# A change to a kernel

A Trainium2 kernel in raw Bass. Each change is traced through the code before it is run; then its result is given, and at the end why.

## The inputs

From the reference program:

~~~python
kernel_name = 'mk_sandwich_d2_jaxref_r8_2efd0b'
~~~

The reference program's inputs, by name, type and shape:

~~~text
L0_attn_x: float32 [8, 256, 128]
L0_attn_Wq: float32 [128, 128]
L0_attn_bq: float32 [128]
L0_attn_Wk: float32 [128, 128]
L0_attn_bk: float32 [128]
L0_attn_Wv: float32 [128, 128]
L0_attn_bv: float32 [128]
L0_attn_Wo: float32 [128, 128]
L0_attn_bo: float32 [128]
L0_attn_J_attn: float32 [16, 8, 8]
L0_attn_lambda_attn: float32 []
L0_ffn_wg: float32 [64, 128]
L0_ffn_shared_w1: float32 [768, 128]
L0_ffn_shared_w2: float32 [128, 384]
L0_ffn_expert_w1: float32 [64, 768, 128]
L0_ffn_expert_w2: float32 [64, 128, 384]
L1_attn_ln_g: float32 [128]
L1_attn_ln_b: float32 [128]
L1_attn_sq_w: float32 [128, 128]
L1_attn_sq_b: float32 [128]
L1_attn_srw_w: float32 [128, 128]
L1_attn_srw_b: float32 [128]
L1_attn_res_scale: float32 [1]
L1_attn_in_proj_w: float32 [128, 512]
L1_attn_conv_w: float32 [256, 4]
L1_attn_conv_b: float32 [256]
L1_attn_x_proj_w: float32 [256, 40]
L1_attn_dt_w: float32 [8, 256]
L1_attn_dt_b: float32 [256]
L1_attn_A_log: float32 [256, 16]
L1_attn_D: float32 [256]
L1_attn_out_proj_w: float32 [256, 128]
L1_ffn_router_w: float32 [128, 8]
L1_ffn_up_w: float32 [7, 128, 512]
L1_ffn_gate_w: float32 [7, 128, 512]
L1_ffn_down_w: float32 [7, 512, 128]
L1_ffn_shared_up_w: float32 [128, 512]
L1_ffn_shared_gate_w: float32 [128, 512]
L1_ffn_shared_down_w: float32 [512, 128]
~~~

## The kernel

This version passes the check below. Parts that the changes do not touch are left out, as marked.

~~~python
from contextlib import ExitStack, contextmanager
import concourse.bass as bass
from concourse import mybir
F32 = mybir.dt.float32
BF16 = mybir.dt.bfloat16
I32 = mybir.dt.int32
ALU = mybir.AluOpType
ACT = mybir.ActivationFunctionType
AX = mybir.AxisListType
P = 128
NB, S, E = 8, 256, 128
TOK = NB * S
NT = TOK // P
TPB = S // P
CH = 512
NCH = TOK // CH
# ... lines 17 to 21 left out
    def sem(name):
        taken.append(nc.alloc_semaphore(prefix + name))
        return taken[-1]
# ... lines 25 to 28 left out
    def __init__(self, eng, sem, passes=None):
        self.eng, self.sem, self.n, self.passes = eng, sem, 0, passes
# ... lines 31 to 38 left out
    def then(self, ins):
        self(ins)
        self.wait()
# ... lines 42 to 72 left out
        at = slice(c * TPC, (c + 1) * TPC)
# ... lines 74 to 96 left out
def attention(nc, io, X, ident, results):
    with ExitStack() as ctx:
        def sb(name, shape, dt=F32):
            return ctx.enter_context(nc.sbuf_tensor(name, shape, dt))
        def psum(name, shape, dt=F32):
            return ctx.enter_context(nc.psum_tensor(name, shape, dt))
        sem = ctx.enter_context(semaphores(nc, "a_"))
# ... lines 104 to 220 left out
            def one(b, s):
                for hh in range(2):
                    u = 2 * b + hh
                    if not isinstance(u, int) or u + 3 < UNITS:
                        stack(b + 1 + hh, 1 - hh, (s + 1 + hh) % 2)
                    if not isinstance(u, int) or u + 1 < UNITS:
                        max_row(u + 1, 1 - hh, (2 * s + hh + 1) % SLOTS)
                    if hh == 0 and (not isinstance(b, int) or b + 2 < NB):
                        bounce_out(b + 2, s)
                for n in range(per_batch):
                    sp.dma_start(cleared_rows[bass.ds(per_batch * b + n, 1)].rearrange("n p x -> (n p) x"), zero[:]
                                 ).then_inc(cleared, 16)
# ... lines 233 to 301 left out
            def one(b, s):
                for hh in range(2):
                    u = 2 * b + hh
                    first = isinstance(u, int) and u == 0
                    for h in range(HU):
                        act.wait_ge(cols_psum, u * HU + h + 1)
                        if not first:
                            act.wait_ge(pv_done, 2 * u - 1 + h // 4)
                        act.activation(PT[:, h], ps2[h % 2][:], ACT.Exp).then_inc(exp_ready, 1)
                        if h == 3 and not first:
                            evacuate(u - 1, 1 - hh)
                        if h == 7 and hh == 0 and not (isinstance(b, int) and b == 0):
                            transposed(b - 1)
# ... lines 315 to 365 left out
            def one(b, s):
                for hh in range(2):
                    u = 2 * b + hh
                    fixed = isinstance(u, int)
                    step.n = first + u * 3
                    for h in range(HU):
                        if not fixed or u + 2 < UNITS:
                            maxima(u + 2, hh, h)
                        if h == 0 and (not fixed or u + 1 < UNITS):
                            split_max(u + 1, 1 - hh)
                        if h == 6 and hh == 1 and (not fixed or b > 0):
                            project(b - 1)
                        if h == 5 and (not fixed or u > 0):
                            normalise(u - 1, 1 - hh)
# ... lines 380 to 475 left out
            def one(b, s, turn):
                for hh in range(2):
                    u, q = 2 * b + hh, 2 * s + hh
                    fixed = isinstance(u, int)
                    pe.wait_ge(max_rows[q], 16 * PARTS * (turn + 1))
                    pe.wait_ge(vb_ready, b + 1)
                    for h in range(HU):
                        by_columns(u, q, h)
                        if not fixed or u + 2 < UNITS:
                            by_rows(u + 2, (q + 2) % SLOTS, turn + s, h)
                        if h == 0 and (not fixed or u + 1 < UNITS):
                            if hh == 0 and (not fixed or b > 1):
                                pe.wait_ge(y_ready, b - 1)
                            if hh == 1 and (not fixed or b > 0):
                                pe.wait_ge(oT_ready, b)
                            max_transposed(u + 1, 1 - hh)
                        if h == 1 and (not fixed or u > 0):
                            pv(u - 1, 1 - hh, s if hh else 1 - s, 1)
                        if h == 4 and hh == 1 and (not fixed or b > 0):
                            if not fixed or u + 1 < UNITS:
                                pe.wait_ge(maxT_ready, u + 2)
                            project(b - 1)
                        if h == 4 and (not fixed or u > 0):
                            to_rows(u - 1, 1 - hh)
                        if h == 5:
                            pv(u, hh, s, 0)
                        if h == 6 and hh == 0 and (not fixed or b > 0):
                            pe.wait_ge(maxT_ready, u + 2)
                            o_transposed(b - 1)
# ... lines 505 to 515 left out
NE, TOPK, CAP, FF = 64, 8, 160, 384
FT = FF // P
GE = 4
NG = NE // GE
# ... lines 520 to 529 left out
def load_group(eng, io, g, W1, W2, loaded):
    eng.dma_start(W1[:], io["w1T"][bass.ds(g, 1)].rearrange("g h e f -> (g h) e f")).then_inc(loaded, 16)
    eng.dma_start(W2[:], io["w2T"][bass.ds(g, 1)].rearrange("g p e j h -> (g p) e j h")).then_inc(loaded, 16)
def route(nc, io, X, ident, rows, slots, tab, ST, W1, W2):
    with ExitStack() as ctx:
        def sb(name, shape, dt=F32):
            return ctx.enter_context(nc.sbuf_tensor("r_" + name, shape, dt))
        def psum(name, shape, dt=F32):
            return ctx.enter_context(nc.psum_tensor("r_" + name, shape, dt))
        sem = ctx.enter_context(semaphores(nc, "r_"))
# ... lines 540 to 547 left out
        one = sb("one", [P, 1])
# ... lines 549 to 552 left out
        early = sb("early", [P, CAP])
# ... lines 554 to 573 left out
        weights_ready, rows_out = sem("weights_ready"), sem("rows_out")
        up_psum, silu_ready, gated, down_psum, down_read = (
            sem("up_psum"), sem("silu_ready"), sem("gated"), sem("down_psum"), sem("down_read"))
# ... lines 577 to 580 left out
        def _(sp):
# ... lines 582 to 588 left out
            sp.dma_start(out[:, :, 0:E], Hn[:]).then_inc(rows_out, 16)
            sp.wait_ge(weights_ready, 1)
            sp.dma_start(out[:, :, E:ROWW], Wt[:]).then_inc(rows_out, 16)
# ... lines 592 to 595 left out
            sp.wait_ge(rows_out, 32)
# ... lines 597 to 599 left out
        def _(pool):
# ... lines 601 to 606 left out
            for n in range(NCH * FT):
# ... lines 608 to 611 left out
                pool.tensor_tensor(act_in[:, c % 2, j, :], silu[:, n % 2], linear[:, n % 2], ALU.mult
                                   ).then_inc(gated, 1)
            pool.wait_ge(picked, 1)
            step.then(pool.tensor_tensor(Wt[:], G[:], M[:], ALU.mult))
            pool.tensor_tensor(Wt[:], Wt[:], per_row(small[:, 2], NE), ALU.mult).then_inc(weights_ready, 1)
        @block.scalar
        def _(act):
            for c in range(NCH):
                act.wait_ge(hT_psum, c + 1)
                act.activation(hT[:, c * CH:(c + 1) * CH], pt[c % 2][:], ACT.Copy).then_inc(hT_ready, 1)
            act.wait_ge(centred, 1)
            act.activation(R[:], G[:], ACT.Exp).then_inc(exp_ready, 1)
            for c in range(NCH):
                for j in range(FT):
                    n = c * FT + j
                    act.wait_ge(up_psum, n + 1)
                    if n > 1:
                        act.wait_ge(gated, n - 1)
                    act.activation(silu[:, n % 2], pairs[n % 2][0][:], ACT.Silu)
                    act.activation(linear[:, n % 2], pairs[n % 2][1][:], ACT.Copy).then_inc(silu_ready, 1)
                act.wait_ge(down_psum, c + 1)
                act.activation(ST[:, c * CH:(c + 1) * CH], pd[:], ACT.Copy).then_inc(down_read, 1)
        @block.vector
        def _(dve):
# ... lines 636 to 660 left out
            v.tensor_tensor(key[:].rearrange("p j h e -> p h j e"), C[:].rearrange("p (h j) e -> p h j e", h=2),
                            M[:].rearrange("p (h j) e -> p h j e", h=2), ALU.mult).then_inc(key_ready, 1)
            dve.wait_ge(keyT_psum, 1)
            step.then(v.tensor_copy(keyT[:], pl[:].rearrange(flat)))
            halves = [keyT[:, i * (TOK // 4):(i + 1) * (TOK // 4)] for i in range(2)]
            behind = late[:, SHIFT:]
            first = step.n
            with dve.Fori(0, ROUNDS) as i:
                done = first + 6 * i
                dve.wait_ge(dve_step, done - 2)
                dve.sem_inc(dve_passes, 1)
                step(v.max(m8[0][:], halves[0]))
                dve.wait_ge(dve_step, done)
                dve.sem_inc(dve_passes, 1)
                step(v.max(m8[1][:], halves[1]))
                dve.wait_ge(dve_step, done + 1)
                step(v.tensor_copy(early[:, bass.ds(8 * i, 8)], m8[0][:]))
                step(v.match_replace(halves[0], m8[0][:], halves[0], 0.0))
                dve.wait_ge(dve_step, done + 2)
# ... lines 680 to 711 left out
        def _(pe):
# ... lines 713 to 724 left out
            for c in range(NCH):
# ... lines 726 to 740 left out
                pe.wait_ge(gated, (c + 1) * FT)
# ... lines 742 to 748 left out
            pe.transpose(pd[:, 0:NSLOT // P], flat_slots[:], ident[0:NSLOT // P, 0:NSLOT // P]).then_inc(slots_psum, 1)
def experts(nc, io, ident, rows, results, tab, W1, W2):
    with ExitStack() as ctx:
        def sb(name, shape, dt=F32):
            return ctx.enter_context(nc.sbuf_tensor("e_" + name, shape, dt))
        def psum(name, shape, dt=F32):
            return ctx.enter_context(nc.psum_tensor("e_" + name, shape, dt))
        sem = ctx.enter_context(semaphores(nc, "e_"))
# ... lines 757 to 775 left out
        up_psum, silu_ready, gated, down_psum, down_ready = (
            sem("up_psum"), sem("silu_ready"), sem("gated"), sem("down_psum"), sem("down_ready"))
# ... lines 778 to 824 left out
            def one(g, s, k):
                ahead = not isinstance(g, int) or g + lead < NG
                if ahead:
                    gather(g + lead, (s + lead) % SLOTS_G, k + (s + lead) // SLOTS_G, 2 * g + lead)
                scatter(g, s, k, 2 * g + lead + 1 if ahead else g + NG)
# ... lines 830 to 833 left out
        def _(act):
            def turned(g, s):
                act.wait_ge(in_psum, g + 1)
                act.activation(GT[s % 2][:], pt[:, 0:GC].rearrange("p c r -> p (c r)"), ACT.Copy).then_inc(in_ready, 1)
            def silus(g, e, first):
                n = GE * g + e
                act.wait_ge(up_psum, n + 1)
                if not (first and e < 2):
                    act.wait_ge(gated, n - 1)
                act.activation(silu[:, e % 2], px2[e % 2][:], ACT.Silu).then_inc(silu_ready, 1)
            def downs(g, j, first):
# ... lines 845 to 847 left out
                act.activation(D_[:, 2 * j * CAP:(2 * j + 2) * CAP], pd[j][:].rearrange("p e c -> p (e c)"),
                               ACT.Copy).then_inc(down_ready, 1)
            turned(0, 0)
            silus(0, 0, True)
            def one(g, s, k):
                first, last = isinstance(g, int) and g == 0, isinstance(g, int) and g == NG - 1
                for e in range(GE):
                    if not (last and e == 3):
                        silus(g if e < 3 else g + 1, (e + 1) % GE, first and e < 3)
                    if e == 2 and not last:
                        turned(g + 1, s + 1)
                    if e == 2:
                        downs(g, 0, first)
                downs(g, 1, first)
            groups(act, one)
        @block.vector
        def _(dve):
            v = dve
            dve.wait_ge(own_ready, 16)
            def gate(g, e, first):
# ... lines 868 to 871 left out
                v.tensor_tensor(A[:, e % 2], px1[e % 2][:], silu[:, e % 2], ALU.mult).then_inc(gated, 1)
# ... lines 873 to 878 left out
            def weigh(g, s, k):
                dve.wait_ge(gathered[s], 16 * GC * (k + 1))
                v.tensor_tensor(wsel[:], G[s][:, :, bass.ds(E + GE * g, GE)], own[:], ALU.mult).then_inc(dve_step, 1)
                dve.wait_ge(dve_step, g + 1)
                v.tensor_reduce(wrow[s % 2][:], wsel[:], AX.X, ALU.add).then_inc(weighed, 1)
            weigh(0, 0, 0)
            gate(0, 0, True)
            def one(g, s, k):
                first, last = isinstance(g, int) and g == 0, isinstance(g, int) and g == NG - 1
                for e in range(GE):
                    if not (last and e == 3):
                        gate(g if e < 3 else g + 1, (e + 1) % GE, first and e < 3)
                    if e == 1 and not first:
                        finish(g - 1, (s - 1) % SLOTS_G, k if s else k - 1)
                    if e == 2 and not last:
                        weigh(g + 1, (s + 1) % SLOTS_G, k + (s + 1) // SLOTS_G)
# ... lines 895 to 897 left out
        def _(pe):
# ... lines 899 to 903 left out
            def up(g, s, k, e, first):
# ... lines 905 to 909 left out
                if not (first and e < 2):
                    pe.wait_ge(gated, n - 1)
# ... lines 912 to 919 left out
            def down(g, slot, e, first):
                n = GE * g + e
                pe.wait_ge(gated, n + 1)
# ... lines 923 to 935 left out
            def one(g, s, k):
                first, last = isinstance(g, int) and g == 0, isinstance(g, int) and g == NG - 1
                after = (s + 1) % SLOTS_G, k + (s + 1) // SLOTS_G
                for e in range(GE):
                    if not (last and e == 3):
                        if e < 3:
                            up(g, s, k, e + 1, first)
                        else:
                            up(g + 1, *after, 0, False)
                    if e == 2 and not last:
                        if not first:
                            pe.wait_ge(out_ready, g)
                        turn(g + 1, *after)
                    if e == 1 and not first:
                        pe.wait_ge(in_ready, g + 1)
                        turn_out(g - 1)
                    down(g, s % 2, e, first)
            groups(pe, one)
            turn_out(NG - 1)
def combine(nc, io, X, ident, results, ST):
    with ExitStack() as ctx:
        def sb(name, shape, dt=F32):
            return ctx.enter_context(nc.sbuf_tensor("c_" + name, shape, dt))
        sem = ctx.enter_context(semaphores(nc, "c_"))
# ... lines 960 to 990 left out
        def _(act):
            for c in range(NCH):
                act.wait_ge(summed, c + 1)
                act.activation(Y[:, c * TPC:(c + 1) * TPC], ps[c][:], ACT.Copy).then_inc(sums_read, 1)
        @block.vector
        def _(dve):
# ... lines 997 to 999 left out
            for c in range(NCH):
                for t in range(c * TPC + 1, (c + 1) * TPC, 2):
                    dve.wait_ge(loaded[t], 16)
                    step(dve.tensor_reduce(odd[:, t // 2, :], Z[:, t].rearrange("p k e -> p e k"), AX.X, ALU.add))
# ... lines 1004 to 1006 left out
                step.then(dve.tensor_tensor(tiles[:, :, 1], tiles[:, :, 1],
                                            odd[:, c * TPC // 2:(c + 1) * TPC // 2], ALU.add))
                norms.statistics(dve, step, 0, c, Y)
                if c:
                    residual(c - 1)
            residual(NCH - 1)
# ... lines 1013 to 1023 stand in the diff
        def psum(name, shape, dt=F32):
            return ctx.enter_context(nc.psum_tensor("m_" + name, shape, dt))
        sem = ctx.enter_context(semaphores(nc, "m_"))
# ... lines 1027 to 1031 left out
        wx = sb("wx", [P, DH, BCR + DR])
# ... lines 1033 to 1035 left out
        alog = sb("alog", [P, DH, DS])
        expA, negA = sb("expa", [P, DH, DS]), sb("nega", [P, DH, DS])
        pick = sb("pick", [BCR, 2 * DS], BF16)
        pickf = sb("pickf", [BCR, 2 * DS])
        diagD = sb("diagd", [P, DH, P])
        gT = sb("gt", [P, NCH, CH])
        hP = sb("hp", [P, NB, PAD + S])
        U, SZ, delta, du = (sb(n, [P, DH, TOK]) for n in ("u", "sz", "delta", "du"))
        dtT = sb("dtT", [DR, TOK])
# ... lines 1045 to 1063 stand in the diff
        padded, taps_ready = sem("padded"), sem("taps_ready")
        conv_ready = sem("conv_ready")
        u_psum, u_ready, z_psum, z_ready = sem("u_psum"), sem("u_ready"), sem("z_psum"), sem("z_ready")
        dbc_psum, dt_ready, bc_read, bc_ready = sem("dbc_psum"), sem("dt_ready"), sem("bc_read"), sem("bc_ready")
        dl_psum, dl_read, e_ready, ln_ready, delta_ready = (
            sem("dl_psum"), sem("dl_read"), sem("e_ready"), sem("ln_ready"), sem("delta_ready"))
# ... lines 1070 to 1076 stand in the diff
        srw_psum, g_ready, tok_psum, tok_read = sem("srw_psum"), sem("g_ready"), sem("tok_psum"), sem("tok_read")
# ... lines 1078 to 1091 stand in the diff
                    u(c)
                if 0 < c <= NCH:
                    dbc(c - 1)
# ... lines 1095 to 1097 left out
        def _(sp):
            for dst, src in ((sq, "sq_w"), (srw, "srw_w"), (win, "in_proj_w"), (wdt, "dt_w"), (pickf, "pick")):
# ... lines 1100 to 1103 left out
            sp.dma_start(wconv[:], io["conv_wT"][:, 0:P].unsqueeze(0).to_broadcast([P, DC, P])).then_inc(loaded, 16)
            sp.dma_start(taps[:], io["conv_w"][P:DI]).then_inc(loaded, 16)
            for n in ("g", "b", "sq_b", "srw_b"):
                sp.dma_start(col(n), io["m_" + n].unsqueeze(1)).then_inc(loaded, 16)
            sp.dma_start(col("scale"), io["res_scale"].unsqueeze(1).to_broadcast([P, 1])).then_inc(loaded, 16)
            for n in ("conv_b", "dt_b", "D"):
# ... lines 1110 to 1123 stand in the diff
            for h in range(DH):
                pool.tensor_scalar(diagD[:, h], ident[:], col("D", h), 1.0, ALU.mult, ALU.mult).then_inc(diag_ready, 1)
            pool.wait_ge(expA_ready, 1)
            pool.tensor_scalar(negA[:], expA[:], -1.0, 1.0, ALU.mult, ALU.mult).then_inc(negA_ready, 1)
            def delta_u(c):
# ... lines 1129 to 1152 stand in the diff
            step = Steps(act, act_step)
            act.wait_ge(loaded, 16 * NLOAD)
            step.then(act.activation(pick[:], pickf[:], ACT.Copy))
            for c in range(NCH):
                act.wait_ge(hT_psum, c + 1)
                act.activation(gT[:, c], bank[c % 2], ACT.Identity, bias=col("b"), scale=col("g")
                               ).then_inc(gT_ready, 1)
            def u(c):
                at = slice(c * CH, (c + 1) * CH)
                act.wait_ge(u_psum, DH * c + 1)
# ... lines 1163 to 1171 stand in the diff
                at = slice(c * CH, (c + 1) * CH)
                for h in range(DH):
                    act.wait_ge(dl_psum, DH * c + h + 1)
                    act.activation(delta[:, h, at], bank[2 + h], ACT.Identity, bias=col("dt_b", h)
                                   ).then_inc(act_step, 1)
                    act.activation(du[:, h, at], bank[2 + h], ACT.Abs, bias=col("dt_b", h)).then_inc(dl_read, 1)
            over_chunks(u, dt, dl)
            act.wait_ge(dl_read, DH * NCH)
            for c in range(NCH):
                at = slice(c * CH, (c + 1) * CH)
                act.activation(du[:, :, at], du[:, :, at], ACT.Exp, scale=-1.0).then_inc(e_ready, 1)
# ... lines 1183 to 1219 stand in the diff
        @block.vector
        def _(dve):
            v = dve
# ... lines 1223 to 1232 left out
            for c in range(NCH):
                dve.wait_ge(sq_psum, c + 1)
                dve.wait_ge(padded, 1)
                v.scalar_tensor_tensor(hP[:, 2 * c:2 * c + 2, PAD:PAD + S],
                                       bank[2 + c % 2].rearrange("p (b t) -> p b t", t=S), col("sq_b"),
                                       gT[:, c].rearrange("p (b t) -> p b t", t=S), ALU.add, ALU.add
                                       ).then_inc(hP_ready, 1)
            def convolve(c):
                dve.wait_ge(u_psum, DH * (c + 1))
# ... lines 1242 to 1248 stand in the diff
                    x = v.scalar_tensor_tensor(u[:, :, back:], raw[:, :, 0:S - back], taps[:, k:k + 1],
                                               u[:, :, back:], ALU.mult, ALU.add)
                    if k < DC - 2:
                        step.then(x)
                x.then_inc(conv_ready, 1)
            def b_and_c(c):
# ... lines 1255 to 1260 stand in the diff
                step(v.tensor_copy(BC[32:64, at], rest[32:64, :]))
                step.then(v.tensor_copy(tmp[64:96, :], rest[64:96, :]))
# ... lines 1263 to 1269 stand in the diff
                step.then(v.tensor_scalar(lost[c], du[:, :, at], 1.0, -1.0, ALU.add, ALU.add))
                step.then(v.tensor_tensor(lost[c], du[:, :, at], lost[c], ALU.subtract))
# ... lines 1272 to 1307 stand in the diff
                                       ALU.add, ALU.mult).then_inc(g_ready, 1)
            gate(0)
            for c in range(NCH):
                if c + 1 < NCH:
                    gate(c + 1)
                at = slice(c * TPC, (c + 1) * TPC)
                dve.wait_ge(tok_psum, c + 1)
                v.scalar_tensor_tensor(N2[:, at], bank[c].rearrange("p (t e) -> p t e", e=E), col("scale"), N1[:, at],
                                       ALU.mult, ALU.add).then_inc(tok_read, 1)
# ... lines 1317 to 1322 left out
        def _(pe):
# ... lines 1324 to 1332 left out
            for c in range(NCH):
# ... lines 1334 to 1338 left out
                pe.matmul(bank[2 + c % 2], sq[:], gT[:, c], start=True, stop=True).then_inc(sq_psum, 1)
            pe.wait_ge(taps_ready, 1)
            def u(c):
                pe.wait_ge(hP_ready, c + 1)
                first, second = (bank[4 + 2 * (c % 2) + j].rearrange("p (b t) -> p b t", t=S) for j in range(DH))
                if c > 1:
                    pe.wait_ge(u_ready, DH * (c - 2) + 1)
# ... lines 1346 to 1353 left out
            def dbc(c):
                pe.wait_ge(u_ready, DH * (c + 1))
# ... lines 1356 to 1371 left out
            pe.wait_ge(u_ready, DH * NCH)
            for i in range(DH * NCH):
                c, h = i // DH, i % DH
                if i > 3:
                    pe.wait_ge(z_ready, i - 3)
                pe.matmul(bank[4 + i % 4].rearrange("p (b t) -> p b t", t=S), win[:, DI + h * P:DI + (h + 1) * P],
                          hP[:, 2 * c:2 * c + 2, PAD:PAD + S], start=True, stop=True).then_inc(z_psum, 1)
            pe.wait_ge(bc_ready, NCH)
# ... lines 1380 to 1425 stand in the diff
                                  start=(h == 0), stop=(h == DH - 1))
                m.then_inc(out_psum, 1)
            def turn_back(c):
                pe.wait_ge(g_ready, c + 1)
                for j in range(TPC):
                    t = c * TPC + j
                    m = pe.transpose(bank[c][:, j * P:(j + 1) * P], U[:, 0, t * P:(t + 1) * P], ident[:])
                m.then_inc(tok_psum, 1)
            project(0)
            for c in range(NCH):
# ... lines 1436 to 1438 left out
                pe.matmul(bank[4 + c], srw[:], gT[:, c], start=True, stop=True).then_inc(srw_psum, 1)
# ... lines 1440 to 1446 left out
TILES = NT + NR
NROW = TILES * P
ALPHA = 2.0
def switch(nc, io, X, ident, xs, ys, out):
    with ExitStack() as ctx:
        def sb(name, shape, dt=F32):
            return ctx.enter_context(nc.sbuf_tensor("s_" + name, shape, dt))
        def psum(name, shape, dt=F32):
            return ctx.enter_context(nc.psum_tensor("s_" + name, shape, dt))
        sem = ctx.enter_context(semaphores(nc, "s_"))
# ... lines 1457 to 1490 left out
        px, py = px_[:, 0:P], py_[:, 0:E]
# ... lines 1492 to 1514 left out
        def _(sp):
# ... lines 1516 to 1526 left out
            def load(j, s):
                sp.dma_start(xt[s][:], src[bass.ds(j, 1)].rearrange("t p c -> (t p) c")).then_inc(x_in[s], 16)
            def store(j, s):
                sp.wait_ge(y_ready, j + 1)
                sp.dma_start(dst[bass.ds(j, 1)].rearrange("t p c -> (t p) c"), yt[s][:]).then_inc(y_out[s], 16)
# ... lines 1532 to 1538 left out
            done = (TILES - 4) // 4 * 4
# ... lines 1540 to 1586 left out
        def _(act):
            for c in range(NCH):
                act.wait_ge(hT_psum, c + 1)
                act.activation(hT[:, c * CH:(c + 1) * CH], pu[c % 2][:], ACT.Copy).then_inc(hT_ready, 1)
            act.wait_ge(centred, 1)
            act.activation(pr[1][:], pr[0][:], ACT.Exp).then_inc(exp_ready, 1)
            def shared_silu(c, half):
                for j in range(half * RT // 2, (half + 1) * RT // 2):
# ... lines 1595 to 1598 left out
                    act.activation(sgate[:, n % 2], pg[n % 2][:], ACT.Silu).then_inc(sh_silu, 1)
            def shared_read(c):
                act.wait_ge(sd_psum, c + 1)
                act.activation(ST[:, c * CH:(c + 1) * CH], pr_[:], ACT.Copy).then_inc(sd_read, 1)
# ... lines 1603 to 1610 left out
            def turned(j, s):
# ... lines 1612 to 1614 left out
                act.activation(xT[s][:], px, ACT.Copy).then_inc(xT_ready, 1)
            def silu(j, s):
# ... lines 1617 to 1619 left out
                act.activation(gl[s][:], pg[s][:], ACT.Silu).then_inc(silu_ready, 1)
            def hidden_turned(j, s):
# ... lines 1622 to 1624 left out
                act.activation(hidT[s][:], ph[:], ACT.Copy).then_inc(hT2_ready, 1)
# ... lines 1626 to 1628 left out
            def one(j, s):
                if not (isinstance(j, int) and j >= TILES - 2):
                    turned(j + 2, s)
                if not (isinstance(j, int) and j >= TILES - 1):
                    silu(j + 1, 1 - s)
                hidden_turned(j, s)
# ... lines 1635 to 1637 left out
        def _(dve):
# ... lines 1639 to 1684 left out
            def shared(c):
                for j in range(RT):
# ... lines 1687 to 1690 left out
                    v.tensor_tensor(sact[:, c % 2, j], sgate[:, n % 2], pu[n % 2][:], ALU.mult).then_inc(sh_gated, 1)
# ... lines 1692 to 1738 left out
        def _(pe):
# ... lines 1740 to 1789 left out
            def turn(j, s4, k4):
# ... lines 1791 to 1793 left out
                pe.transpose(px, xt[s4][:, 0:E], ident[:]).then_inc(xT_psum, 1)
# ... lines 1795 to 1822 left out
            def one(j, s4, k4):
                last = isinstance(j, int)
                if not (last and j >= TILES - 2):
                    turn(j + 2, (s4 + 2) % 4, k4 + (s4 + 2) // 4)
                if not (last and j >= TILES - 1):
                    up(j + 1, (s4 + 1) % 2)
                if not (last and j == 0):
                    down(j - 1, (s4 + 1) % 2)
                hidden(j, s4 % 2)
# ... lines 1832 to 1853 left out
def sandwich(nc, io, out):
    rows = nc.dram_tensor("expert_rows", (TOK, ROWW), F32, kind="Internal").ap()
    results = nc.dram_tensor("pick_results", (NZ, E), F32, kind="Internal").ap()
# ... lines 1857 to 1862 stand in the diff
        attention(nc, io, X, ident, results)
        with ExitStack() as ffn:
            ST = ffn.enter_context(nc.sbuf_tensor("shared_T", [P, TOK], F32))
            tab = ffn.enter_context(nc.sbuf_tensor("row_table", [P, NG, 2, GC], I32))
            W1 = [ffn.enter_context(nc.sbuf_tensor(f"w1_{i}", [P, GE, 2 * FF], F32)) for i in range(2)]
            W2 = [ffn.enter_context(nc.sbuf_tensor(f"w2_{i}", [P, GE, FT, E], F32)) for i in range(2)]
# ... lines 1869 to 1875 stand in the diff
    import concourse.bacc as bacc
    from concourse.bass_utils import run_bass_kernel_spmd
# ... lines 1878 to 1895 left out
    pick = np.zeros((3 * bc_rows, bc_rows), np.float32)
# ... lines 1897 to 1917 left out
    io, fed = {}, {}
    for name, array in arrays.items():
        fed[f"in_{name}_dram"] = np.ascontiguousarray(array)
        io[name] = nc.dram_tensor(f"in_{name}_dram", array.shape, mybir.dt.from_np(array.dtype),
                                  kind="ExternalInput").ap()
# ... lines 1923 to 1926 left out
~~~

## The check

Each version is built for the chip and then run in the instruction-level simulator with its race detector on. The run must end, and the outputs must be finite and agree with the reference within bounds. A version can fail by a data race, a semaphore race, a deadlock, NaN or inf, wrong values, a read of memory that it has not written, or a refusal by the build. The simulator fills memory that was never written with NaN and refuses most reads of bytes that still belong to an earlier tile.

## Change 1, to the kernel above

~~~diff
--- before.py
+++ after.py
@@ -1013,11 +1013,12 @@
 DI, DS, DR, DC = 256, 16, 8, 4
 DH = DI // P
 PAD = DC - 1
-TH = TOK // 2
-HB = TH // S
-HCH = TH // CH
+UN = NCH * DS
+BG = 4
+BRING = 4
+HRING = 3
 BCR = 3 * 2 * DS
-def mamba(nc, io, X, ident):
+def mamba(nc, io, X, ident, brows):
     with ExitStack() as ctx:
         def sb(name, shape, dt=F32):
             return ctx.enter_context(nc.sbuf_tensor("m_" + name, shape, dt))
@@ -1045,19 +1046,21 @@
         BC = sb("bc", [BCR, TOK], BF16)
         rest = sb("rest", [BCR, CH])
         tmp = sb("tmp", [BCR, CH], BF16)
-        Bn, Cn = ([sb(f"{n}{i}", [P, TH]) for i in range(2)] for n in ("bn", "cn"))
-        dA = [[sb(f"da{i}{h}", [P, HB, S]) for h in range(DH)] for i in range(2)]
-        dBu = [[sb(f"dbu{i}{h}", [P, TH]) for h in range(DH)] for i in range(2)]
-        hst = [sb(f"h{h}", [P, TH]) for h in range(DH)]
-        hC = [[sb(f"hc{i}{h}", [P, TH]) for h in range(DH)] for i in range(2)]
-        acc = [psum(f"acc{i}", [P, CH]) for i in range(4)]
-        pB, pC = psum("pb", [P, TH]), psum("pc", [P, TH])
-        bank = [x[:] for x in acc] + [x[:, c * CH:(c + 1) * CH] for x in (pB, pC) for c in range(HCH)]
+        Brow = sb("brow", [DS, TOK])
+        Bs = [sb(f"bs{i}", [P, BG, CH]) for i in range(BRING)]
+        dBu = [sb(f"dbu{i}", [P, DH, CH]) for i in range(2)]
+        hst = [sb(f"h{i}", [P, DH, CH]) for i in range(2)]
+        hC = [sb(f"hc{i}", [P, DH, CH]) for i in range(HRING)]
+        spare = [sb(f"spare{i}", [P, DH, CH]) for i in range(2)]
+        logs = (hC[0][:], hC[1][:], gT[:, 0:DH], gT[:, DH:2 * DH])
+        acc = [psum(f"acc{h}", [P, CH]) for h in range(DH)]
+        pC = [psum(f"pc{i}", [P, CH]) for i in range(2)]
+        dA = [psum(f"da{i}", [P, DH, 2, S]) for i in range(2)]
+        bank = ([x[:] for x in (*acc, *pC)]
+                + [x[:, h].rearrange("p b t -> p (b t)") for x in dA for h in range(DH)])
         vecs = {"g": 0, "b": 1, "sq_b": 2, "srw_b": 3, "scale": 4, "conv_b": 6, "dt_b": 8, "D": 10}
         def col(name, i=0):
             return vec[:, vecs[name] + i:vecs[name] + i + 1]
-        def halves(x):
-            return x.rearrange("p (h t) -> p h t", h=DH)
         loaded = sem("loaded")
         norms, n1_ready, n2_ready, x_done = Norms(sb, sem, 3), sem("n1_ready"), sem("n2_ready"), sem("x_done")
         hT_psum, gT_ready, sq_psum, hP_ready = sem("hT_psum"), sem("gT_ready"), sem("sq_psum"), sem("hP_ready")
@@ -1070,7 +1073,7 @@
         du_ready, diag_ready, expA_ready, dA_zero = (
             sem("du_ready"), sem("diag_ready"), sem("expA_ready"), sem("dA_zero"))
         negA_ready = sem("negA_ready")
-        b_psum, c_psum, b_ready, c_ready = sem("b_psum"), sem("c_psum"), sem("b_ready"), sem("c_ready")
+        c_psum, rows_ready, rows_out, b_loaded = sem("c_psum"), sem("rows_ready"), sem("rows_out"), sem("b_loaded")
         dA_ready, dBu_ready, h_ready, hC_ready, hC_used = (
             sem("dA_ready"), sem("dBu_ready"), sem("h_ready"), sem("hC_ready"), sem("hC_used"))
         y_gated, out_psum, out_ready = sem("y_gated"), sem("out_psum"), sem("out_ready")
@@ -1078,14 +1081,9 @@
         dve_step, pool_step, act_step = sem("dve_step"), sem("pool_step"), sem("act_step")
         block = ctx.enter_context(nc.Block())
         NLOAD = 21
-        def over_states(eng, one):
-            one(0, 0)
-            one(1, 1)
-            with eng.Fori(1, DS // 2 - 1) as i:
-                for s in range(2):
-                    one(2 * i + s, s)
-            one(DS - 2, 0)
-            one(DS - 1, 1)
+        def units():
+            for m in range(UN):
+                yield m, m // DS, m % DS, m % 2
         def over_chunks(u, dbc, dl):
             for c in range(NCH + 2):
                 if c < NCH:
@@ -1110,14 +1108,28 @@
                 for h in range(DH):
                     sp.dma_start(col(n, h), io["m_" + n][h * P:(h + 1) * P].unsqueeze(1)).then_inc(loaded, 16)
             sp.wait_ge(loaded, 16 * NLOAD)
+            def rows_to_dram(c):
+                sp.wait_ge(rows_ready, c + 1)
+                sp.dma_start(brows[:, c * CH:(c + 1) * CH], Brow[:, c * CH:(c + 1) * CH]).then_inc(rows_out, 16)
+            def spread(p):
+                c, g = p // (DS // BG), p % (DS // BG)
+                sp.wait_ge(rows_out, 16 * (c + 1))
+                if p >= BRING:
+                    sp.wait_ge(dBu_ready, BG * (p - BRING + 1))
+                sp.dma_start(Bs[p % BRING][:], brows[g * BG:(g + 1) * BG, c * CH:(c + 1) * CH].unsqueeze(0)
+                             .to_broadcast([P, BG, CH])).then_inc(b_loaded, 16)
+            rows_to_dram(0)
+            for p in range(BRING):
+                spread(p)
+            for c in range(1, NCH):
+                rows_to_dram(c)
+            for p in range(BRING, UN // BG):
+                spread(p)
         @block.gpsimd
         def _(pool):
             step = Steps(pool, pool_step)
             norms.prepare(pool)
             pool.memset(hP[:, :, 0:PAD], 0.0).then_inc(padded, 1)
-            for i in range(2):
-                for h in range(DH):
-                    pool.memset(dA[i][h][:, :, 0:1], 0.0).then_inc(dA_zero, 1)
             norms.roots(pool, step, 0)
             norms.roots(pool, step, 1)
             pool.wait_ge(loaded, 16 * NLOAD)
@@ -1129,24 +1141,18 @@
                 pool.wait_ge(delta_ready, c + 1)
                 at = slice(c * CH, (c + 1) * CH)
                 pool.tensor_tensor(du[:, :, at], delta[:, :, at], U[:, :, at], ALU.mult).then_inc(du_ready, 1)
-            for c in range(HCH):
-                delta_u(c)
-            pool.wait_ge(du_ready, HCH)
-            for hf in range(2):
-                def one(n, s):
-                    m = hf * DS + n
-                    for h in range(DH):
-                        k = m * DH + h
-                        pool.wait_ge(b_ready, m + 1)
-                        if not (isinstance(m, int) and m < 2):
-                            pool.wait_ge(h_ready, k - 2 * DH + 1)
-                        pool.tensor_tensor(dBu[s][h][:], du[:, h, hf * TH:(hf + 1) * TH], Bn[s][:], ALU.mult
-                                           ).then_inc(dBu_ready, 1)
-                    if hf == 0 and isinstance(n, int) and n == 0:
-                        for c in range(HCH, NCH):
-                            delta_u(c)
-                        pool.wait_ge(du_ready, NCH)
-                over_states(pool, one)
+            delta_u(0)
+            for m, c, n, s in units():
+                if n == 0:
+                    if c + 1 < NCH:
+                        delta_u(c + 1)
+                    pool.wait_ge(du_ready, c + 1)
+                if m % BG == 0:
+                    pool.wait_ge(b_loaded, 16 * (m // BG + 1))
+                if m > 1:
+                    pool.wait_ge(h_ready, m - 1)
+                row = Bs[m // BG % BRING][:, m % BG, :].unsqueeze(1).to_broadcast([P, DH, CH])
+                pool.tensor_tensor(dBu[s][:], du[:, :, c * CH:(c + 1) * CH], row, ALU.mult).then_inc(dBu_ready, 1)
             norms.roots(pool, step, 2)
         @block.scalar
         def _(act):
@@ -1163,9 +1169,10 @@
                 act.activation(U[:, 0, at], bank[4 + 2 * (c % 2)], ACT.Silu, bias=col("conv_b", 0)
                                ).then_inc(u_ready, 1)
                 act.wait_ge(conv_ready, c + 1)
-                act.activation(U[:, 1, at], dBu[0][c % 2][:, 0:CH], ACT.Silu).then_inc(u_ready, 1)
+                act.activation(U[:, 1, at], dBu[0][:, c % 2, :], ACT.Silu).then_inc(u_ready, 1)
             def dt(c):
                 act.wait_ge(dbc_psum, c + 1)
+                act.activation(Brow[:, c * CH:(c + 1) * CH], bank[c % 2][0:DS, :], ACT.Copy).then_inc(rows_ready, 1)
                 act.activation(dtT[:, c * CH:(c + 1) * CH], bank[c % 2][BCR:BCR + DR, :], ACT.Copy
                                ).then_inc(dt_ready, 1)
             def dl(c):
@@ -1183,37 +1190,24 @@
             act.activation(expA[:], alog[:], ACT.Exp).then_inc(expA_ready, 1)
             for c in range(NCH):
                 act.wait_ge(e_ready, c + 1)
-                act.activation(halves(hC[c // 2][c % 2][:]), du[:, :, c * CH:(c + 1) * CH], ACT.Ln, bias=1.0
+                act.activation(logs[c], du[:, :, c * CH:(c + 1) * CH], ACT.Ln, bias=1.0
                                ).then_inc(ln_ready, 1)
             for i in range(DH * NCH):
                 c, h = i // DH, i % DH
                 act.wait_ge(z_psum, i + 1)
                 act.activation(SZ[:, h, c * CH:(c + 1) * CH], bank[4 + i % 4], ACT.Silu).then_inc(z_ready, 1)
-            act.wait_ge(dA_zero, 2 * DH)
+            act.wait_ge(dA_zero, 2)
             act.wait_ge(negA_ready, 1)
-            for hf in range(2):
-                act.wait_ge(delta_ready, HCH * (hf + 1))
-                def one(n, s):
-                    m = hf * DS + n
-                    early = isinstance(m, int) and m < 2
-                    act.wait_ge(b_psum, m + 1)
-                    if not early:
-                        act.wait_ge(dBu_ready, DH * (m - 1))
-                    act.activation(Bn[s][:], pB[:], ACT.Copy).then_inc(b_ready, 1)
-                    for h in range(DH):
-                        k = m * DH + h
-                        if not early:
-                            act.wait_ge(h_ready, k - 2 * DH + 1)
-                        act.activation(dA[s][h][:, :, 1:S],
-                                       delta[:, h, hf * TH:(hf + 1) * TH].rearrange("p (b t) -> p b t", t=S)[:, :, 1:S],
-                                       ACT.Exp, scale=negA[:, h, bass.ds(n, 1)]).then_inc(dA_ready, 1)
-                    act.wait_ge(c_psum, m + 1)
-                    if isinstance(m, int) and m == 0:
-                        act.wait_ge(delta_ready, NCH)
-                    if not early:
-                        act.wait_ge(hC_ready, DH * (m - 1))
-                    act.activation(Cn[s][:], pC[:], ACT.Copy).then_inc(c_ready, 1)
-                over_states(act, one)
+            for m, c, n, s in units():
+                if n == 0:
+                    act.wait_ge(delta_ready, c + 1)
+                if m > 1:
+                    act.wait_ge(h_ready, m - 1)
+                for h in range(DH):
+                    x = act.activation(dA[s][:, h, :, 1:S],
+                                       delta[:, h, c * CH:(c + 1) * CH].rearrange("p (b t) -> p b t", t=S)[:, :, 1:S],
+                                       ACT.Exp, scale=negA[:, h, n:n + 1])
+                x.then_inc(dA_ready, 1)
             for c in range(NCH):
                 act.wait_ge(out_psum, c + 1)
                 act.activation(gT[:, c], bank[c], ACT.Copy).then_inc(out_ready, 1)
@@ -1242,7 +1236,7 @@
                 if c > 1:
                     dve.wait_ge(u_ready, DH * (c - 1))
                 raw = bank[4 + 2 * (c % 2) + 1].rearrange("p (b t) -> p b t", t=S)
-                u = dBu[0][c % 2][:, 0:CH].rearrange("p (b t) -> p b t", t=S)
+                u = dBu[0][:, c % 2, :].rearrange("p (b t) -> p b t", t=S)
                 step.then(v.tensor_scalar(u, raw, taps[:, DC - 1:DC], col("conv_b", 1), ALU.mult, ALU.add))
                 for k in range(DC - 1):
                     back = DC - 1 - k
@@ -1255,6 +1249,7 @@
                 at = slice(c * CH, (c + 1) * CH)
                 dve.wait_ge(dbc_psum, c + 1)
                 dve.wait_ge(dt_ready, c + 1)
+                dve.wait_ge(rows_ready, c + 1)
                 step.then(v.tensor_copy(BC[:, at], bank[c % 2][0:BCR, :]))
                 v.tensor_tensor(rest[:], bank[c % 2][0:BCR, :], BC[:, at], ALU.subtract).then_inc(bc_read, 1)
                 dve.wait_ge(bc_read, c + 1)
@@ -1263,7 +1258,7 @@
                 v.tensor_tensor(BC[64:96, at], rest[64:96, :], tmp[64:96, :], ALU.subtract).then_inc(bc_ready, 1)
                 dve.wait_ge(bc_ready, c + 1)
             over_chunks(convolve, b_and_c, lambda c: None)
-            lost = [halves(x[:]) for x in (*hst, *Cn)]
+            lost = [x[:] for x in (*hst, *spare[:2])]
             for c in range(NCH):
                 at = slice(c * CH, (c + 1) * CH)
                 dve.wait_ge(e_ready, c + 1)
@@ -1272,36 +1267,43 @@
             for c in range(NCH):
                 at = slice(c * CH, (c + 1) * CH)
                 dve.wait_ge(ln_ready, c + 1)
-                step.then(v.tensor_tensor(lost[c], lost[c], halves(hC[c // 2][c % 2][:]), ALU.add))
+                step.then(v.tensor_tensor(lost[c], lost[c], logs[c], ALU.add))
                 v.scalar_tensor_tensor(delta[:, :, at], delta[:, :, at], 0.0, lost[c], ALU.max, ALU.add
                                        ).then_inc(delta_ready, 1)
+            dve.wait_ge(z_ready, DH * NCH)
+            for i in range(2):
+                v.memset(dA[i][:, :, :, 0:1], 0.0).then_inc(dA_zero, 1)
             dve.wait_ge(delta_ready, NCH)
-            for hf in range(2):
-                def one(n, s):
-                    m = hf * DS + n
-                    early = isinstance(m, int) and m < 2
-                    for h in range(DH):
-                        k = m * DH + h
-                        dve.wait_ge(dA_ready, k + 1)
-                        dve.wait_ge(dBu_ready, k + 1)
-                        if not (isinstance(m, int) and m < 1):
-                            dve.wait_ge(hC_ready, k - DH + 1)
-                        v.tensor_tensor_scan(hst[h][:], dA[s][h][:].rearrange("p b t -> p (b t)"), dBu[s][h][:], 0.0,
-                                             ALU.mult, ALU.add).then_inc(h_ready, 1)
-                    for h in range(DH):
-                        k = m * DH + h
-                        dve.wait_ge(h_ready, k + 1)
-                        dve.wait_ge(c_ready, m + 1)
-                        if not early:
-                            dve.wait_ge(hC_used, k - 2 * DH + 1)
-                        v.tensor_tensor(hC[s][h][:], hst[h][:], Cn[s][:], ALU.mult).then_inc(hC_ready, 1)
-                over_states(dve, one)
-                dve.wait_ge(hC_used, DS * DH * (hf + 1))
-                dve.wait_ge(z_ready, DH * NCH)
+            dve.wait_ge(dA_zero, 2)
+            def advance(m, s):
+                dve.wait_ge(dA_ready, m + 1)
+                dve.wait_ge(dBu_ready, m + 1)
+                if m > 1:
+                    dve.wait_ge(hC_ready, m - 1)
+                v.tensor_tensor_scan(hst[s][:].rearrange("p h t -> p (h t)"),
+                                     dA[s][:].rearrange("p h b t -> p (h b t)"),
+                                     dBu[s][:].rearrange("p h t -> p (h t)"), 0.0, ALU.mult, ALU.add
+                                     ).then_inc(h_ready, 1)
+            def read_out(m, s):
+                dve.wait_ge(h_ready, m + 1)
+                dve.wait_ge(c_psum, m + 1)
+                if m >= HRING:
+                    dve.wait_ge(hC_used, m - HRING + 1)
+                v.tensor_tensor(hC[m % HRING][:], hst[s][:], pC[s][:].unsqueeze(1).to_broadcast([P, DH, CH]), ALU.mult
+                                ).then_inc(hC_ready, 1)
+            def gated(c):
+                dve.wait_ge(hC_used, DS * (c + 1))
                 for h in range(DH):
-                    for c in range(HCH):
-                        at = slice(hf * TH + c * CH, hf * TH + (c + 1) * CH)
-                        v.tensor_tensor(SZ[:, h, at], SZ[:, h, at], acc[2 * h + c][:], ALU.mult).then_inc(y_gated, 1)
+                    at = slice(c * CH, (c + 1) * CH)
+                    v.tensor_tensor(SZ[:, h, at], SZ[:, h, at], acc[h][:], ALU.mult).then_inc(y_gated, 1)
+            advance(0, 0)
+            for m, c, n, s in units():
+                if m + 1 < UN:
+                    advance(m + 1, (m + 1) % 2)
+                read_out(m, s)
+                if c and n == 0:
+                    gated(c - 1)
+            gated(NCH - 1)
             def gate(c):
                 dve.wait_ge(srw_psum, c + 1)
                 v.scalar_tensor_tensor(U[:, 0, c * CH:(c + 1) * CH], bank[4 + c], col("srw_b"), gT[:, c],
@@ -1380,46 +1382,29 @@
             pe.wait_ge(dl_read, DH * NCH)
             pe.wait_ge(diag_ready, DH)
             pe.wait_ge(z_ready, DH * NCH)
-            for hf in range(2):
-                def spread(n, hf=hf):
-                    m = hf * DS + n
-                    for p, row, read, done in ((pB, 0, b_ready, b_psum), (pC, DS, c_ready, c_psum)):
-                        if not (isinstance(m, int) and m == 0):
-                            pe.wait_ge(read, m)
-                        for c in range(HCH):
-                            x = pe.matmul(p[:, c * CH:(c + 1) * CH],
-                                          pick[:, bass.ds(n + row, 1)].to_broadcast([BCR, P]),
-                                          BC[:, hf * TH + c * CH:hf * TH + (c + 1) * CH], start=True, stop=True)
-                        x.then_inc(done, 1)
-                def add(n, s, last=False):
+            def broadcast(m, c, n, s):
+                if m > 1:
+                    pe.wait_ge(hC_ready, m - 1)
+                pe.matmul(pC[s][:], pick[:, DS + n:DS + n + 1].to_broadcast([BCR, P]), BC[:, c * CH:(c + 1) * CH],
+                          start=True, stop=True).then_inc(c_psum, 1)
+            def add(m, c, n):
+                if n == 0:
+                    if c:
+                        pe.wait_ge(y_gated, DH * c)
                     for h in range(DH):
-                        pe.wait_ge(hC_ready, (hf * DS + n) * DH + h + 1)
-                        for c in range(HCH):
-                            x = pe.matmul(acc[2 * h + c][:], ident[:], hC[s][h][:, c * CH:(c + 1) * CH],
-                                          start=False, stop=last)
-                        x.then_inc(hC_used, 1)
-                def one(n, s):
-                    first, last = isinstance(n, int) and n == 0, isinstance(n, int) and n == DS - 1
-                    if first and hf == 0:
-                        spread(0)
-                    if not last:
-                        spread(n + 1)
-                    elif hf == 0:
-                        spread(0, hf=1)
-                    if first:
-                        if hf:
-                            pe.wait_ge(y_gated, DH * HCH)
-                        for h in range(DH):
-                            for c in range(HCH):
-                                pe.matmul(acc[2 * h + c][:], diagD[:, h],
-                                          U[:, h, hf * TH + c * CH:hf * TH + (c + 1) * CH], start=True, stop=False)
-                    else:
-                        add(n - 1, 1 - s)
-                over_states(pe, one)
-                add(DS - 1, 1, last=True)
-            pe.wait_ge(y_gated, 2 * DH * HCH)
-            pe.wait_ge(b_ready, 2 * DS)
-            pe.wait_ge(c_ready, 2 * DS)
+                        pe.matmul(acc[h][:], diagD[:, h], U[:, h, c * CH:(c + 1) * CH], start=True, stop=False)
+                pe.wait_ge(hC_ready, m + 1)
+                for h in range(DH):
+                    x = pe.matmul(acc[h][:], ident[:], hC[m % HRING][:, h, :], start=False, stop=(n == DS - 1))
+                x.then_inc(hC_used, 1)
+            broadcast(0, 0, 0, 0)
+            for m, c, n, s in units():
+                if m + 1 < UN:
+                    broadcast(m + 1, (m + 1) // DS, (m + 1) % DS, (m + 1) % 2)
+                add(m, c, n)
+            pe.wait_ge(y_gated, DH * NCH)
+            pe.wait_ge(h_ready, UN)
+            pe.wait_ge(hC_ready, UN)
             def project(c):
                 for h in range(DH):
                     m = pe.matmul(bank[c], wout[:, h, :], SZ[:, h, c * CH:(c + 1) * CH],
@@ -1857,6 +1842,7 @@
     slots = nc.dram_tensor("expert_slots", (NSLOT,), F32, kind="Internal").ap()
     xs = nc.dram_tensor("sorted_rows", (NROW, XW), F32, kind="Internal").ap()
     ys = nc.dram_tensor("sorted_results", (NROW + 1, E), F32, kind="Internal").ap()
+    brows = nc.dram_tensor("state_inputs", (DS, TOK), F32, kind="Internal").ap()
     with ExitStack() as ctx:
         X = ctx.enter_context(nc.sbuf_tensor("X", [P, NT, E], F32))
         ident = ctx.enter_context(nc.sbuf_tensor("identity", [P, P], F32))
@@ -1869,7 +1855,7 @@
             route(nc, io, X, ident, rows, slots, tab, ST, W1, W2)
             experts(nc, io, ident, rows, results, tab, W1, W2)
             combine(nc, io, X, ident, results, ST)
-        mamba(nc, io, X, ident)
+        mamba(nc, io, X, ident, brows)
         switch(nc, io, X, ident, xs, ys, out)
 def kernel(**inputs):
     import numpy as np
~~~

### Trace

1. The diff, in order.
 - Constants and signature: `TH`, `HB`, `HCH` go; `UN`=4·16=64, `BG`=4, `BRING`=4, `HRING`=3 arrive, and `brows` becomes a parameter.
 - Buffers: `Bn`, `Cn`, SBUF `dA` and `pB` go. `Brow`, `Bs[4]`, `dBu[2]`, `hst[2]`, `hC[3]`, `spare[2]` and PSUM `acc[2]`, `pC[2]`, `dA[2]` arrive; `bank` is remapped.
 - Semaphores: `b_psum`, `b_ready`, `c_ready` go; `rows_ready`, `rows_out`, `b_loaded` arrive.
 - Loops: `over_states` becomes the unrolled `units()`.
 - SP: `rows_to_dram` and `spread`, on SP's queue.
 - Pool: the `dA` memset goes; there is one `dBu` product per unit.
 - ACT: copy into `Brow`; `logs`; exps into PSUM `dA`.
 - DVE: `rows_ready` wait, `lost` from `hst` and `spare`, memsets of `dA`, `advance`, `read_out`, `gated`.
 - PE: `broadcast`, `add`, end waits.
 - DRAM: `brows` of (16, 2048).

2. Space. PSUM: `acc` takes 2 banks and `pC` 2; each `dA` is 2·2·256·4 = 4096 B, or 2 banks, so 4 together. The sum is 8 banks, exactly full. In SBUF per partition, the removed buffers are 72 KiB (8+8+16+16+8+16). The new ones are 8+32+8+8+12+8 = 76 KiB. Growth is 4 KiB; the allocations in the omitted lines prevent a full total.

3. Bank map. `bank[0..1]`=`acc`, `bank[2..3]`=`pC`, `bank[4..7]`=the `dA` halves. The conv and z stages use 4 to 7, the dt stages 0 to 3. DVE memsets column 0 of `dA` after `z_ready` reaches 8, so ACT has read all z results. ACT's exps write columns 1:S only after `dA_zero` ≥ 2. PE reaches `broadcast(0)` after `dl_read` 8, so banks 2 and 3 are free.

4. `Brow`. ACT copies `bank[c % 2][0:DS, :]` and then makes `dtT` from the same bank. DVE's `b_and_c` waits on `dt_ready` and the new `rows_ready`, so ACT and DVE do not meet in that bank. Rows 0..15 hold B: the old code selected B with row offset 0 and C with offset `DS`. `Brow` is written before its DMA because `rows_to_dram(c)` waits on `rows_ready` c+1.

5. Operands. `tensor_tensor_scan` takes `dA` from PSUM and `dBu` from SBUF; `read_out` takes `hst` from SBUF and `pC` from PSUM. Each has one PSUM tensor input, as the Trainium skill's PSUM page requires of VectorE. Pool's product reads `du` and `Bs`, both SBUF. The 1024-long scan resets at t=0 of every (h, b), because those four columns were zeroed. All PSUM writes are fp32.

6. Recurrence rings. At m=0, `advance(0)` needs `dA_ready` 1 and `dBu_ready` 1. At m=2, ACT and Pool wait `h_ready` ≥ 1, so scan 0 has released `dA[0]` and `dBu[0]`; `advance(2)` waits `hC_ready` ≥ 1, so `hst[0]` was read. `read_out(3)` waits `hC_used` ≥ 1 before reusing `hC[0]`. `broadcast(2)` waits `hC_ready` ≥ 1 before rewriting `pC[0]`. At m=63 the same counts give 62, 62, 61 and 62.

7. Is there a cycle at a chunk boundary? At m=16 DVE does `advance(17)`, `read_out(16)` (needs `c_psum` 17, `hC_used` 14), then `gated(0)`, which needs `hC_used` 16. PE has issued `broadcast(16)` before `add(15)`, so both counts arrive. PE's `add(16)` waits `y_gated` 2, which `gated(0)` provides. No cycle, and the `acc` read is ordered against the next `start=True`.

8. Temporary aliases. `logs[2]`, `logs[3]` lie in `gT`, whose last printed readers before `ln` are the sq matmuls and the `hP` additions. `lost` lies in `hst` and `spare`; DVE itself writes and reads it, with `step.then` between. The convolve target `dBu[0][:, c % 2, :]` is read by ACT before delta exists, and Pool's first `dBu` write follows `delta_ready`. PE finishes with `h_ready` and `hC_ready` at 64 before reusing banks 2 to 7.

9. `Bs` reuse. `spread(4)` waits `dBu_ready` ≥ 4, so units 0..3 no longer need `Bs[0]`; `spread(15)` waits 48, which is the end of group 11. Slot reuse is closed.

10. Does Pool's wait identify its own load? SP runs `for p in range(BRING): spread(p)`. For p=0..3 the only wait is `rows_out` ≥ 16, so four DMAs to `Bs[0..3]` go out back to back, each `.then_inc(b_loaded, 16)` on one semaphore. Pool, at m=0, executes `pool.wait_ge(b_loaded, 16 * (m // BG + 1))`, that is ≥ 16. All four can be in flight. The Trainium skill's DMA page states that a DMA's 16 comes as separate increments from engines that finish independently. It adds that two DMAs in flight sharing a semaphore can let the wait pass before the first has landed, and asks for one semaphore per in-flight slot. For example, 12 counts from DMA 0 and 4 from DMA 1 meet 16 while part of `Bs[0]` is unwritten. No printed line orders DMA 1's increments after DMA 0's completion or after Pool's wait.

11. Could the common SP queue order them? The same skill page says completion is not FIFO per issuing engine. Kernel code elsewhere uses separate semaphores for overlapped loads: `x_in[s]`, `gathered[s]`, `loaded[t]`. The question of step 10 therefore stays open against the change.

12. `rows_out` repeats it. `for c in range(1, NCH): rows_to_dram(c)` issues three DMAs with no wait on `rows_out` among them. `spread(4)` has c=1 and waits `rows_out` ≥ 32; after DMA 0's 16, the other 16 may be a mixture from chunks 1, 2 and 3. It can then read `brows` columns 512..1023 before they land. Only c=0 (nothing else yet issued) and c=3 (total 64) are unambiguous.

13. Weighing. Rings, banks, operands and progress hold on the printed lines. The fault lies in the counting of overlapping DMAs, first met at Pool's `b_loaded` ≥ 16, then at `rows_out` ≥ 32. Stale `Bs` or `brows` bytes would be the consequence, but the ambiguous wait itself is what a race detector meets first. A semaphore race is forecast; the residual doubt is whether the detector treats one queue's DMAs as ordered.

Verdict before the run: it fails with a semaphore race (chance of passing: 14 in 100).

### Result

The version failed with a semaphore race.

~~~text
SemaphoreRace: SP (I-6007) waits for semaphore $134 m_rows_out >= 32, which can be met by SP (I-6001) (incremented it to 32) and also by SP (I-6005) (incremented it to 64): on hardware the wait may pass after either.
~~~

## Trying a fix

Step 12 found this fault: spread(4) waits m_rows_out >= 32, reachable by the chunk 1 store (I-6001, likely) or by a later one (I-6005, to 64). Step 10's b_loaded has the same slip, so both need a semaphore per chunk or slot.

~~~diff
--- before.py
+++ after.py
@@ -1074,5 +1074,7 @@
             sem("du_ready"), sem("diag_ready"), sem("expA_ready"), sem("dA_zero"))
         negA_ready = sem("negA_ready")
-        c_psum, rows_ready, rows_out, b_loaded = sem("c_psum"), sem("rows_ready"), sem("rows_out"), sem("b_loaded")
+        c_psum, rows_ready = sem("c_psum"), sem("rows_ready")
+        rows_out = [sem(f"rows_out{i}") for i in range(NCH)]
+        b_loaded = [sem(f"b_loaded{i}") for i in range(BRING)]
         dA_ready, dBu_ready, h_ready, hC_ready, hC_used = (
             sem("dA_ready"), sem("dBu_ready"), sem("h_ready"), sem("hC_ready"), sem("hC_used"))
@@ -1111,12 +1113,12 @@
             def rows_to_dram(c):
                 sp.wait_ge(rows_ready, c + 1)
-                sp.dma_start(brows[:, c * CH:(c + 1) * CH], Brow[:, c * CH:(c + 1) * CH]).then_inc(rows_out, 16)
+                sp.dma_start(brows[:, c * CH:(c + 1) * CH], Brow[:, c * CH:(c + 1) * CH]).then_inc(rows_out[c], 16)
             def spread(p):
                 c, g = p // (DS // BG), p % (DS // BG)
-                sp.wait_ge(rows_out, 16 * (c + 1))
+                sp.wait_ge(rows_out[c], 16)
                 if p >= BRING:
                     sp.wait_ge(dBu_ready, BG * (p - BRING + 1))
                 sp.dma_start(Bs[p % BRING][:], brows[g * BG:(g + 1) * BG, c * CH:(c + 1) * CH].unsqueeze(0)
-                             .to_broadcast([P, BG, CH])).then_inc(b_loaded, 16)
+                             .to_broadcast([P, BG, CH])).then_inc(b_loaded[p % BRING], 16)
             rows_to_dram(0)
             for p in range(BRING):
@@ -1149,5 +1151,5 @@
                     pool.wait_ge(du_ready, c + 1)
                 if m % BG == 0:
-                    pool.wait_ge(b_loaded, 16 * (m // BG + 1))
+                    pool.wait_ge(b_loaded[m // BG % BRING], 16 * (m // BG // BRING + 1))
                 if m > 1:
                     pool.wait_ge(h_ready, m - 1)
~~~

Each rows_out semaphore receives one DMA, so 16 names its chunk. Each b_loaded semaphore receives four; its next load waits for dBu_ready of the group whose Pool products followed the earlier wait, so at most one is in flight. Counts 16 to 64 match groups 0 to 15. Six more semaphores should fit. Rings and waits elsewhere are unchanged; the remaining risk is a fault hidden behind this message or in lines left out. Chance of passing: 87 in 100.

The patched version passed the check.

The run confirms that the build accepts six more semaphores and that the `rows_out` wait is no longer reported; the `b_loaded` wait was never reported, and it passes in the patched form; the patched version was not run on a chip. The patch cures the fault and gives up no overlap: all SP stores and loads keep their places in the queue, and only the counting changes. The `b_loaded` hunks were not tested apart from the `rows_out` ones, so their need rests on the same rule and not on a message.

## Why change 1 failed

The deciding rule is on the Trainium skill's DMA page: a DMA's 16 arrives as separate engine increments. Where a wait counts DMA increments, an increment that it did not count is safe only when ordered after the wait or after the increments that it counted; those of chunks 2 and 3 were neither. Before the change B reached Pool through PE matmuls and an ACT copy, guarded by `b_psum` and `b_ready`, with no DMA between. By that page a chip could be harmed too (not run).

The trace in hindsight. Step 12 names the reported wait and value; step 10 gives the rule. Step 13 is false in "first met at Pool's `b_loaded` ≥ 16, then at `rows_out` ≥ 32": the message names `rows_out`, and Pool must first pass `delta_u(0)` and `delta_u(1)`, hence `delta_ready` 2, which follows every chunk's `rows_ready` on ACT. Step 13's doubt whether one queue's DMAs count as ordered is settled for the increments of `rows_out` at this wait: the message does not accept them as such. No run named the Pool fault of step 10; it follows from the printed lines by the same rule, and the patched version removes it. Step 4's layout of B in rows 0..15 rested partly on left-out lines.

When a change issues several DMAs without waiting between them, check each wait on their shared semaphore: a threshold below the value to which all DMAs that may be issued before the wait passes can bring the semaphore does not tell which DMA has landed, unless the DMAs that it does not count are ordered after those that it counts.
